# Output stage: the final residual add moved from a Pool tensor add into an accumulating DMA onto the `t_pm` ring, with new store and reuse semaphores

A Trainium2 kernel in raw Bass, reviewed for correctness before it was run.

## The reference

~~~python
import numpy as np
import jax
import jax.numpy as jnp
def _softmax(x, axis=-1):
    return jax.nn.softmax(x, axis=axis)
def _gelu(x):
    return jax.nn.gelu(x, approximate=True)
def _silu(x):
    return jax.nn.silu(x)
def _sigmoid(x):
    return jax.nn.sigmoid(x)
def _layernorm(x, axis=-1, eps=1e-5):
    m = jnp.mean(x, axis=axis, keepdims=True)
    v = jnp.var(x, axis=axis, keepdims=True)
    return (x - m) / jnp.sqrt(v + eps)
def _scatter_add(tgt, idx, src, axis=0):
    return tgt.at[idx].add(src)
def _segment_sum(src, seg, n):
    return jax.ops.segment_sum(src, seg, n)
kernel_name = 'mk_metaformer_d1_conv_nchw96_209364'
def setup_inputs(seed: int = 0):
    np.random.seed(seed)
    _w = jnp.asarray
    def _rec_inputs():
        import jax
        import jax.numpy as jnp
        _gk = jax.random.key(seed)
        x = -0.0003483 + 1 * jax.random.normal(jax.random.fold_in(_gk, 1), (16, 96, 96, 96), jnp.float32)
        return x
    x = _rec_inputs()
    def _L0_conv_setup():
        import jax, jax.numpy as jnp
        import numpy as np
        K = 3
        def _unfold(x, k):
            n, c, H, W = x.shape
            Lh, Lw = (H // k, W // k)
            p = x.reshape(n, c, Lh, k, Lw, k)
            p = p.transpose(0, 2, 4, 1, 3, 5)
            return p.reshape(n, Lh * Lw, c, k, k)
        def _fold(p, n, Lh, Lw, ch, k):
            p = p.reshape(n, Lh, Lw, ch, k, k)
            p = p.transpose(0, 3, 1, 4, 2, 5)
            return p.reshape(n, ch, Lh * k, Lw * k)
        def _forward(x, w_mask, w_i1, b_i1, w_i2, b_i2, w_l1, b_l1, w_l2, b_l2, w_conv):
            n, c, H, W = x.shape
            k = K
            Lh, Lw = (H // k, W // k)
            L = Lh * Lw
            NL = n * L
            patches = _unfold(x, k).reshape(NL, c, k, k)
            x_norm = jnp.sqrt((patches ** 2).sum(axis=1))
            w_norm = jnp.sqrt((w_mask ** 2).sum(axis=1))
            y = jnp.einsum('ncij,vc->nvij', patches, w_mask)
            y = y / (x_norm[:, None] * w_norm[None, :, None, None])
            flat = y.reshape(NL, -1)
            idx = jnp.argmax(flat, axis=1)
            max_sim = jnp.take_along_axis(flat, idx[:, None], axis=1)
            max_ch = idx // (k * k)
            max_col = idx % (k * k)
            sim_map_max = jnp.take_along_axis(y, jnp.broadcast_to(max_ch[:, None, None, None], (NL, 1, k, k)), axis=1).reshape(NL, k * k)
            x_flat = patches.reshape(NL, c, k * k)
            max_act = jnp.take_along_axis(x_flat, jnp.broadcast_to(max_col[:, None, None], (NL, c, 1)), axis=2)[:, :, 0]
            vc_vec = w_mask[max_ch]
            integrate = max_act * max_sim + vc_vec * (1.0 - max_sim)
            inp = jnp.concatenate([integrate, sim_map_max], axis=1)
            h = jax.nn.leaky_relu(inp @ w_i1.T + b_i1, 0.2)
            vcs = jnp.tanh(h @ w_i2.T + b_i2)
            h1 = jax.nn.relu(vcs @ w_l1.T + b_l1)
            h2 = h1 @ w_l2.T + b_l2
            h2 = h2.reshape(NL, c // k, k, k)
            out_p = jnp.einsum('ncij,oc->noij', h2, w_conv)
            return _fold(out_p, n, Lh, Lw, c, k)
        key = jax.random.key(seed)
        ks = jax.random.split(key, 12)
        n, ch, res, k, vc = (16, 96, 96, 3, 512)
        c_in = ch // k
        l1_out = c_in * k * k
        s = 0.05
        return {'x': jax.random.normal(ks[0], (n, ch, res, res), jnp.float32), 'w_mask': jax.random.normal(ks[1], (vc, ch), jnp.float32) * s, 'w_i1': jax.random.normal(ks[2], (ch * 3, ch + k * k), jnp.float32) * s, 'b_i1': jnp.zeros((ch * 3,), jnp.float32), 'w_i2': jax.random.normal(ks[3], (ch, ch * 3), jnp.float32) * s, 'b_i2': jnp.zeros((ch,), jnp.float32), 'w_l1': jax.random.normal(ks[4], (l1_out // 2, ch), jnp.float32) * s, 'b_l1': jnp.zeros((l1_out // 2,), jnp.float32), 'w_l2': jax.random.normal(ks[5], (l1_out, l1_out // 2), jnp.float32) * s, 'b_l2': jnp.zeros((l1_out,), jnp.float32), 'w_conv': jax.random.normal(ks[6], (ch, c_in), jnp.float32) * s}
    _L0_conv_all = _L0_conv_setup()
    _L0_conv_in = {k: v for k, v in _L0_conv_all.items() if k in ('w_mask', 'w_i1', 'b_i1', 'w_i2', 'b_i2', 'w_l1', 'b_l1', 'w_l2', 'b_l2', 'w_conv', )}
    del _L0_conv_all
    def _L0_ffn_setup():
        import jax, jax.numpy as jnp
        import numpy as np
        def _float_quantize(x, exp_bits, man_bits):
            bias = 2 ** (exp_bits - 1) - 1
            _, e = jnp.frexp(x)
            e = e - 1
            e = jnp.maximum(e, 1 - bias)
            scale = jnp.exp2((e - man_bits).astype(x.dtype))
            q = jnp.round(x / scale) * scale
            max_val = jnp.asarray((2.0 - 2.0 ** (-man_bits)) * 2.0 ** bias, x.dtype)
            q = jnp.where(jnp.abs(q) > max_val, jnp.sign(q) * jnp.inf, q)
            return jnp.where(x == 0, jnp.zeros_like(x), q)
        EXP_MUL, MAN_MUL = (5, 2)
        EXP_ACC, MAN_ACC = (5, 10)
        q_mul = lambda x: _float_quantize(x, EXP_MUL, MAN_MUL)
        q_acc = lambda x: _float_quantize(x, EXP_ACC, MAN_ACC)
        def _qlinear(x, W, b):
            y = q_acc(jnp.einsum('bsk,nk->bsn', q_mul(x), q_mul(W)))
            return q_acc(y + q_mul(b))
        key = jax.random.key(seed)
        ks = jax.random.split(key, 5)
        n_embd, hidden = (96, 4 * 96)
        B, S = (16, 4096)
        s_in = 1.0 / np.sqrt(n_embd)
        s_h = 1.0 / np.sqrt(hidden)
        return {'x': jax.random.normal(ks[0], (B, S, n_embd), jnp.float32), 'W1': jax.random.normal(ks[1], (hidden, n_embd), jnp.float32) * s_in, 'b1': jax.random.normal(ks[2], (hidden,), jnp.float32) * s_in, 'W2': jax.random.normal(ks[3], (n_embd, hidden), jnp.float32) * s_h, 'b2': jax.random.normal(ks[4], (n_embd,), jnp.float32) * s_h}
    _L0_ffn_all = _L0_ffn_setup()
    _L0_ffn_in = {k: v for k, v in _L0_ffn_all.items() if k in ('W1', 'b1', 'W2', 'b2', )}
    del _L0_ffn_all
    return {
        "x": x,
        "L0_conv_w_mask": _L0_conv_in["w_mask"],
        "L0_conv_w_i1": _L0_conv_in["w_i1"],
        "L0_conv_b_i1": _L0_conv_in["b_i1"],
        "L0_conv_w_i2": _L0_conv_in["w_i2"],
        "L0_conv_b_i2": _L0_conv_in["b_i2"],
        "L0_conv_w_l1": _L0_conv_in["w_l1"],
        "L0_conv_b_l1": _L0_conv_in["b_l1"],
        "L0_conv_w_l2": _L0_conv_in["w_l2"],
        "L0_conv_b_l2": _L0_conv_in["b_l2"],
        "L0_conv_w_conv": _L0_conv_in["w_conv"],
        "L0_ffn_W1": _L0_ffn_in["W1"],
        "L0_ffn_b1": _L0_ffn_in["b1"],
        "L0_ffn_W2": _L0_ffn_in["W2"],
        "L0_ffn_b2": _L0_ffn_in["b2"],
    }
def reference(x, L0_conv_w_mask, L0_conv_w_i1, L0_conv_b_i1, L0_conv_w_i2, L0_conv_b_i2, L0_conv_w_l1, L0_conv_b_l1, L0_conv_w_l2, L0_conv_b_l2, L0_conv_w_conv, L0_ffn_W1, L0_ffn_b1, L0_ffn_W2, L0_ffn_b2):
    import jax
    import jax.numpy as jnp
    def _L0_conv_ref(x, w_mask, w_i1, b_i1, w_i2, b_i2, w_l1, b_l1, w_l2, b_l2, w_conv):
        import jax, jax.numpy as jnp
        import numpy as np
        K = 3
        def _unfold(x, k):
            n, c, H, W = x.shape
            Lh, Lw = (H // k, W // k)
            p = x.reshape(n, c, Lh, k, Lw, k)
            p = p.transpose(0, 2, 4, 1, 3, 5)
            return p.reshape(n, Lh * Lw, c, k, k)
        def _fold(p, n, Lh, Lw, ch, k):
            p = p.reshape(n, Lh, Lw, ch, k, k)
            p = p.transpose(0, 3, 1, 4, 2, 5)
            return p.reshape(n, ch, Lh * k, Lw * k)
        def _forward(x, w_mask, w_i1, b_i1, w_i2, b_i2, w_l1, b_l1, w_l2, b_l2, w_conv):
            n, c, H, W = x.shape
            k = K
            Lh, Lw = (H // k, W // k)
            L = Lh * Lw
            NL = n * L
            patches = _unfold(x, k).reshape(NL, c, k, k)
            x_norm = jnp.sqrt((patches ** 2).sum(axis=1))
            w_norm = jnp.sqrt((w_mask ** 2).sum(axis=1))
            y = jnp.einsum('ncij,vc->nvij', patches, w_mask)
            y = y / (x_norm[:, None] * w_norm[None, :, None, None])
            flat = y.reshape(NL, -1)
            idx = jnp.argmax(flat, axis=1)
            max_sim = jnp.take_along_axis(flat, idx[:, None], axis=1)
            max_ch = idx // (k * k)
            max_col = idx % (k * k)
            sim_map_max = jnp.take_along_axis(y, jnp.broadcast_to(max_ch[:, None, None, None], (NL, 1, k, k)), axis=1).reshape(NL, k * k)
            x_flat = patches.reshape(NL, c, k * k)
            max_act = jnp.take_along_axis(x_flat, jnp.broadcast_to(max_col[:, None, None], (NL, c, 1)), axis=2)[:, :, 0]
            vc_vec = w_mask[max_ch]
            integrate = max_act * max_sim + vc_vec * (1.0 - max_sim)
            inp = jnp.concatenate([integrate, sim_map_max], axis=1)
            h = jax.nn.leaky_relu(inp @ w_i1.T + b_i1, 0.2)
            vcs = jnp.tanh(h @ w_i2.T + b_i2)
            h1 = jax.nn.relu(vcs @ w_l1.T + b_l1)
            h2 = h1 @ w_l2.T + b_l2
            h2 = h2.reshape(NL, c // k, k, k)
            out_p = jnp.einsum('ncij,oc->noij', h2, w_conv)
            return _fold(out_p, n, Lh, Lw, c, k)
        return _forward(x, w_mask, w_i1, b_i1, w_i2, b_i2, w_l1, b_l1, w_l2, b_l2, w_conv)
    def _L0_ffn_ref(x, W1, b1, W2, b2):
        import jax, jax.numpy as jnp
        import numpy as np
        def _float_quantize(x, exp_bits, man_bits):
            bias = 2 ** (exp_bits - 1) - 1
            _, e = jnp.frexp(x)
            e = e - 1
            e = jnp.maximum(e, 1 - bias)
            scale = jnp.exp2((e - man_bits).astype(x.dtype))
            q = jnp.round(x / scale) * scale
            max_val = jnp.asarray((2.0 - 2.0 ** (-man_bits)) * 2.0 ** bias, x.dtype)
            q = jnp.where(jnp.abs(q) > max_val, jnp.sign(q) * jnp.inf, q)
            return jnp.where(x == 0, jnp.zeros_like(x), q)
        EXP_MUL, MAN_MUL = (5, 2)
        EXP_ACC, MAN_ACC = (5, 10)
        q_mul = lambda x: _float_quantize(x, EXP_MUL, MAN_MUL)
        q_acc = lambda x: _float_quantize(x, EXP_ACC, MAN_ACC)
        def _qlinear(x, W, b):
            y = q_acc(jnp.einsum('bsk,nk->bsn', q_mul(x), q_mul(W)))
            return q_acc(y + q_mul(b))
        h = jax.nn.relu(_qlinear(x, W1, b1))
        y = _qlinear(h, W2, b2)
        return y
    def _gn(v, G=32, eps=1e-5):
        B_, C_, H_, W_ = v.shape
        g = v.reshape(B_, G, C_ // G, H_, W_)
        m = jnp.mean(g, axis=(2, 3, 4), keepdims=True)
        s = jnp.var(g, axis=(2, 3, 4), keepdims=True)
        return ((g - m) / jnp.sqrt(s + eps)).reshape(v.shape)
    def _ln_c(v, eps=1e-6):
        m = jnp.mean(v, axis=1, keepdims=True)
        s = jnp.var(v, axis=1, keepdims=True)
        return (v - m) / jnp.sqrt(s + eps)
    def _ln_t(v, eps=1e-5):
        m = jnp.mean(v, axis=-1, keepdims=True)
        s = jnp.var(v, axis=-1, keepdims=True)
        return (v - m) / jnp.sqrt(s + eps)
    def _to_tokens(v):
        B_, C_, H_, W_ = v.shape
        return v.reshape(B_, C_, H_ * W_).transpose(0, 2, 1)
    def _from_tokens(t, like):
        B_, C_, H_, W_ = like.shape
        return t.transpose(0, 2, 1).reshape(B_, C_, H_, W_)
    x = x + _L0_conv_ref(_ln_c(x), L0_conv_w_mask, L0_conv_w_i1, L0_conv_b_i1, L0_conv_w_i2, L0_conv_b_i2, L0_conv_w_l1, L0_conv_b_l1, L0_conv_w_l2, L0_conv_b_l2, L0_conv_w_conv)
    t = _to_tokens(x)
    t = t + _L0_ffn_ref(_ln_t(t), L0_ffn_W1, L0_ffn_b1, L0_ffn_W2, L0_ffn_b2)
    x = _from_tokens(t, x)
    return x
_drawn_inputs = setup_inputs
def setup_inputs(seed=0):
    import zlib
    import numpy as np
    out = dict(_drawn_inputs(seed))
    spreads = {'L0_conv_b_i1': (0.0, 0.33),
     'L0_conv_b_i2': (0.0, 0.268),
     'L0_conv_b_l1': (0.0, 0.1),
     'L0_conv_b_l2': (0.0, 0.1)}
    factors = {}
    for name, (base, spread) in spreads.items():
        noise = np.random.default_rng([zlib.crc32(name.encode()), seed]).standard_normal(out[name].shape)
        drawn = base * np.exp(spread * noise) if base else spread * noise
        out[name] = jnp.asarray(drawn.astype(out[name].dtype))
    for name, factor in factors.items():
        out[name] = (out[name] * factor).astype(out[name].dtype)
    return out
~~~

## The kernel before

This version passed the check below.

Parts that the change does not touch are left out, as marked.

~~~python
from contextlib import ExitStack
import concourse.bass as bass
from concourse import mybir
ALU = mybir.AluOpType
ACT = mybir.ActivationFunctionType
AX_X = mybir.AxisListType.X
F32 = mybir.dt.float32
F32R = mybir.dt.float32r
F16 = mybir.dt.float16
F8 = mybir.dt.float8e5
I32 = mybir.dt.int32
U32 = mybir.dt.uint32
P = 128
C = 96
J = 9
V = 512
NH = 3
H1 = 144
HA = 112
HB = H1 - HA
CC = 32
HID = 384
JC = J * C
JP = J * P
JM = JC + J + 1
HALF = [(0, 5), (5, 9)]
GROUPS = [(0, 2), (2, 4), (4, 6), (6, 8), (8, 9)]
NG = len(GROUPS)
NC = 9
TOK = JP // 3
QUARTIC = (-0.6773455142974854, 0.9603146314620972, -3.18097186088562, 2.961082935333252)
LOAD, SPLIT, MATCH, SELECT, PICK, MIX, INPUT, HIDDEN, CONV, NORM, FFN, FFN2, STORE = range(13)
RING = 8
def build(nc, x_cm, x_pm, w_mask, w_i1t, b_i1, w_i2t, b_i2, w_l1t, b_l1, w_l2, b_l2, w_convt,
          w_1t, b_1, w_2t, b_2, out):
    NT = x_cm.shape[0]
    SLOTS = NT + STORE
    x_rows = x_pm.rearrange("t p (j c) -> (t p j) c", c=C)
    with ExitStack() as ctx:
        def sb(name, shape, dt=F32):
            return ctx.enter_context(nc.sbuf_tensor(name, shape, dt))
        def sem(name):
            return ctx.enter_context(nc.semaphore(name))
        proto_rows = nc.dram_tensor("proto_rows", [V, 2 * C], F32, kind="Internal").ap()
        y_ps = [ctx.enter_context(nc.psum_tensor(f"y_ps{b}", [P, 2, 512], F32)) for b in range(2)]
        bank = [ctx.enter_context(nc.psum_tensor(f"bank{b}", [P, 512], F32)) for b in range(4)]
# ... lines 47 to 49 left out
        iota_j = sb("iota_j", [P, J])
        row_base = sb("row_base", [P, NT])
        iota_i = sb("iota_i", [P, J + NT], I32)
        proto = sb("proto", [P, 4, 2 * C])
        proto_t = sb("proto_t", [C, V])
# ... lines 55 to 82 left out
        wst = sb("wst", [P, 4, 6])
        wmv = sb("wmv", [P, 4, 2])
        wss = sb("wss", [P, 4])
        wrs = sb("wrs", [P, 4])
        wtmp = sb("wtmp", [P, 4])
        wtmp2 = sb("wtmp2", [P, 4])
        xc = [sb(f"xc{b}", [C, JP]) for b in range(2)]
        xh = [sb(f"xh{b}", [C, JP], F32R) for b in range(2)]
        xl = [sb(f"xl{b}", [C, JP], F32R) for b in range(2)]
        xp = [sb(f"xp{b}", [P, JC]) for b in range(RING)]
        best_y = [sb(f"best_y{b}", [P, J]) for b in range(2)]
        stats = [sb(f"stats{b}", [P, J, 6]) for b in range(2)]
        m_dif = sb("m_dif", [P, J])
        m_sq = sb("m_sq", [P, J])
        x_sums = [sb(f"x_sums{b}", [P, J, 2]) for b in range(RING)]
        mean_t = [sb(f"mean_t{b}", [P, J]) for b in range(2)]
        sq_junk = sb("sq_junk", [P, JC])
        va = [sb(f"va{b}", [P, 4 * J]) for b in range(2)]
        ra = [sb(f"ra{b}", [P, 4 * J]) for b in range(RING)]
        eps = sb("eps", [P, 2 * J])
        r_t = sb("r_t", [P, 4 * J])
        r_u = sb("r_u", [P, 4 * J])
        r_v = sb("r_v", [P, 4 * J])
        r1 = sb("r1", [P, 4 * J])
        cosj = sb("cosj", [P, J])
        top = [sb(f"top{b}", [P, 8]) for b in range(4)]
        top_j = sb("top_j", [P, 8], U32)
        one_j = sb("one_j", [P, J])
        junk_mean = sb("junk_mean", [P, J])
        junk_rstd = sb("junk_rstd", [P, J])
        x_index = [sb(f"x_index{b}", [P, 1], U32) for b in range(2)]
        sel_mean = [sb(f"sel_mean{b}", [P, 1]) for b in range(2)]
        sel_rstd = [sb(f"sel_rstd{b}", [P, 1]) for b in range(2)]
        xsel = [sb(f"xsel{b}", [P, C]) for b in range(2)]
        xn = [sb(f"xn{b}", [P, C]) for b in range(4)]
        xnt = sb("xnt", [C, P])
        top_v = sb("top_v", [P, 8])
        w_index = [sb(f"w_index{b}", [P, 8], U32) for b in range(2)]
        wsel = [sb(f"wsel{b}", [P, 2 * C]) for b in range(2)]
        prod = sb("prod", [P, JC])
        t_dev = [sb(f"t_dev{b}", [P, JC]) for b in range(2)]
        simraw = sb("simraw", [P, J])
        rest = [sb(f"rest{b}", [P, 1]) for b in range(2)]
        wterm = sb("wterm", [P, C])
        mix_in = [sb(f"mix_in{b}", [P, C + J + 1]) for b in range(2)]
        mix_t = sb("mix_t", [C + J + 1, P])
        hid = sb("hid", [C, NH * P])
        vcs = sb("vcs", [C + 1, P])
        h1f = sb("h1f", [HA + 1, 2, P])
        h1h = sb("h1h", [HA + 1, 2, P], F32R)
        h1l = sb("h1l", [HA + 1, P], F32R)
        t_pm = [sb(f"t_pm{b}", [P, JC]) for b in range(RING)]
        tq = [sb(f"tq{b}", [P, JC], F16) for b in range(2)]
        tqt = [sb(f"tqt{b}", [C, JP], F16) for b in range(2)]
        y16 = sb("y16", [P, NH, 3, TOK + 8], F16)
        h16 = sb("h16", [P, NH, J, P + 8], F16)
        h8 = [sb(f"h8{b}", [P, NH, JP], F8) for b in range(2)]
        z16 = sb("z16", [P, JC], F16)
        zb = sb("zb", [P, JC], F16)
        o_pm = [sb(f"o_pm{b}", [P, JC]) for b in range(2)]
        s_mask = sem("prototypes_loaded")
        s_setup = sem("setup_loaded")
        s_pool0 = sem("pool_constants")
        s_dve0 = sem("dve_constants")
        s_comb = sem("comb_copied")
        s_apart = sem("waits_apart")
        s_pe0 = sem("pe_constants")
        s_tab = sem("proto_rows_stored")
        s_xc = [sem(f"xc_loaded{b}") for b in range(2)]
        s_xp = [sem(f"xp_loaded{b}") for b in range(RING)]
        s_xh = sem("xh_ready")
        s_xl = sem("xl_ready")
        s_y = sem("y_filled")
        s_yd = sem("y_drained")
        s_dve = sem("dve_step")
        s_xi = sem("x_index_ready")
        s_xg = [sem(f"xsel_gathered{b}") for b in range(2)]
        s_xn = sem("xn_ready")
        s_xnf = sem("xnt_filled")
        s_xnt = sem("xnt_ready")
        s_ys = sem("ysel_filled")
        s_wi = sem("w_index_ready")
        s_wg = [sem(f"wsel_gathered{b}") for b in range(2)]
        s_pr = sem("prod_ready")
        s_prd = sem("prod_used")
        s_mi = sem("mix_in_ready")
        s_mf = sem("mix_t_filled")
        s_mt = sem("mix_t_ready")
        s_i1 = sem("i1_filled")
        s_hid = sem("hid_ready")
        s_i2 = sem("i2_filled")
        s_vcs = sem("vcs_ready")
        s_l1 = sem("l1_filled")
        s_h1h = sem("h1h_ready")
        s_h1l = sem("h1l_ready")
        s_h1s = sem("h1h_low_part_ready")
        s_cv = sem("conv_filled")
        s_t = sem("t_ready")
        s_mean = sem("mean_t_ready")
        s_sq = sem("sq_t_ready")
        s_rest = sem("rest_ready")
        s_wt = sem("wterm_ready")
        s_rt = sem("root_ready")
        s_dev = sem("t_dev_ready")
        s_tq = sem("tq_ready")
        s_tf = sem("tqt_filled")
        s_tt = sem("tqt_ready")
        s_f1 = sem("ffn1_filled")
        s_y16 = sem("y16_ready")
        s_h16 = sem("h16_ready")
        s_h8 = sem("h8_ready")
        s_f2 = sem("ffn2_filled")
        s_z = sem("z16_ready")
        s_zb = sem("zb_ready")
        s_o = sem("out_ready")
        s_os = [sem(f"out_stored{b}") for b in range(2)]
        block = ctx.enter_context(nc.Block())
        class Run:
            def __init__(self, eng):
                self.eng = eng
            def live(self, s, stage):
                return 0 <= s - stage < NT
            def wait(self, sem, value):
                if value > 0:
                    self.eng.wait_ge(sem, value)
            def landed(self, sems, t):
                n = len(sems)
                self.wait(sems[t % n], 16 * (t // n + 1))
            def apart(self):
                self.eng.sem_inc(s_apart, 1)
            def slots(self, body):
                for s in range(SLOTS):
                    body(s)
        class Steps:
            def __init__(self, run, n):
                self.run, self.n, self.kept = run, n, {}
            def done(self, name, ins):
                ins.then_inc(s_dve, 1)
                self.n += 1
                self.kept[name] = self.n
            def need(self, name):
                self.run.wait(s_dve, self.kept[name])
        N_SETUP = 22
        POOL_A = 5
        POOL0 = 14
        N_DVE0 = 13
        @block.sync
        def _(sp):
            sp.dma_start(proto[:, :, 0:C], w_mask.rearrange("(p q) c -> p q c", q=4)).then_inc(s_mask, 16)
            for dst, src in [
                (i1_w[0:C + J, :], w_i1t), (i1_w[C + J:C + J + 1, :], b_i1),
                (i2_w[:], w_i2t.rearrange("(q k) n -> k q n", q=NH)), (i2_b[:], b_i2),
            ]:
                sp.dma_start(dst, src).then_inc(s_setup, 16)
            sp.wait_ge(s_pool0, 2)
            sp.dma_start(l1_w[0:C, 0, 0:HA], w_l1t[:, 0:HA]).then_inc(s_setup, 16)
            sp.dma_start(l1_w[C:C + 1, 0, 0:HA], b_l1[:, 0:HA]).then_inc(s_setup, 16)
            for i in range(3):
                sp.dma_start(l1_w[0:C, 1, HB * i:HB * (i + 1)], w_l1t[:, HA:]).then_inc(s_setup, 16)
                sp.dma_start(l1_w[C:C + 1, 1, HB * i:HB * (i + 1)], b_l1[:, HA:]).then_inc(s_setup, 16)
            sp.wait_ge(s_dve0, 1)
            sp.dma_start(proto_rows.rearrange("(p q) c -> p q c", q=4), proto[:]).then_inc(s_tab, 16)
            run = Run(sp)
            def slot(s):
                if run.live(s, LOAD):
                    t = s
                    run.wait(s_xh, t - 1)
                    run.wait(s_xl, t - 1)
                    sp.dma_start(xc[t % 2][:], x_cm[t]).then_inc(s_xc[t % 2], 16)
                if run.live(s, SPLIT):
                    t = s - SPLIT
                    run.wait(s_t, 2 * (t - RING + 1))
                    sp.dma_start(xp[t % RING][:], x_pm[t]).then_inc(s_xp[t % RING], 16)
                if run.live(s, STORE):
                    t = s - STORE
                    run.wait(s_o, t + 1)
                    sp.dma_start(out[t], o_pm[t % 2][:]).then_inc(s_os[t % 2], 16)
            run.slots(slot)
            for b in range(2):
                sp.wait_ge(s_os[b], 16 * (NT // 2))
            sp.wait_ge(s_tab, 16)
        @block.gpsimd
        def _(pool):
            done = [0]
            def step(ins):
                ins.then_inc(s_pool0, 1)
                done[0] += 1
                pool.wait_ge(s_pool0, done[0])
            step(pool.memset(l1_w[:], 0.0))
            step(pool.memset(l1_w[C:C + 1, 0, HA:], 1.0))
            step(pool.memset(ident[:], 0.0))
            step(pool.affine_select(out=ident[:], in_=ident[:], compare_op=ALU.not_equal, fill=1.0, base=0,
                                    pattern=[[-1, P]], channel_multiplier=1))
            step(pool.memset(comb[:], 0.0))
            assert done[0] == POOL_A
            step(pool.iota(iota_i[:, 0:J], pattern=[[1, J]], base=0, channel_multiplier=0))
            step(pool.iota(iota_i[:, J:], pattern=[[JP, NT]], base=0, channel_multiplier=J))
            for b in range(2):
                step(pool.memset(mix_in[b][:, C + J:], 1.0))
                step(pool.memset(tq[b][:], 0.0))
            for b in range(2):
                step(pool.memset(va[b][:], 1.0))
            step(pool.memset(vcs[C:C + 1, :], 1.0))
            assert done[0] == POOL0
            pool.wait_ge(s_tab, 16)
            run = Run(pool)
            def gather_x(s):
                if run.live(s, SELECT):
                    t = s - SELECT
                    run.wait(s_xi, t + 1)
                    run.wait(s_xn, t - 1)
                    run.apart()
                    pool.indirect_dma_start(
                        out=xsel[t % 2][:], out_offset=None, in_=x_rows,
                        in_offset=bass.IndirectOffsetOnAxis(ap=x_index[t % 2][:, 0:1], axis=0)).then_inc(s_xg[t % 2], 16)
            def lock(s):
                if run.live(s, MATCH) or run.live(s, NORM):
                    run.wait(s_rt, s - MATCH + 1)
            def t_norm(s):
                if run.live(s, NORM):
                    t = s - NORM
                    run.wait(s_dev, t + 1)
                    run.wait(s_tf, 2 * (t - 1))
                    run.apart()
                    pool.tensor_tensor(
                        tq[t % 2][:].bitcast(F8).rearrange("p (j c b) -> p j c b", j=J, b=2)[:, :, :, 1],
                        t_dev[t % 2][:].rearrange("p (j c) -> p j c", c=C),
                        ra[(s - MATCH) % RING][:, 3 * J:4 * J].unsqueeze(2).to_broadcast([P, J, C]), ALU.mult,
                        saturate=False).then_inc(s_tq, 1)
            def t_center(s):
                if run.live(s, CONV):
                    t = s - CONV
                    run.wait(s_mean, t + 1)
                    run.wait(s_t, 2 * (t + 1))
                    run.wait(s_tq, t - 1)
                    pool.tensor_tensor(
                        t_dev[t % 2][:].rearrange("p (j c) -> p j c", c=C),
                        t_pm[t % RING][:].rearrange("p (j c) -> p j c", c=C),
                        mean_t[t % 2][:].unsqueeze(2).to_broadcast([P, J, C]), ALU.subtract).then_inc(s_dev, 1)
            def product(s):
                if run.live(s, MIX):
                    t = s - MIX
                    run.landed(s_wg, t)
                    run.wait(s_prd, t)
                    pool.tensor_tensor(
                        prod[:].rearrange("p (j c) -> p j c", c=C),
                        xp[t % RING][:].rearrange("p (j c) -> p j c", c=C),
                        wsel[t % 2][:, C:2 * C].unsqueeze(1).to_broadcast([P, J, C]),
                        ALU.mult).then_inc(s_pr, 1)
            def output(s):
                if run.live(s, STORE):
                    t = s - STORE
                    run.wait(s_zb, t + 1)
                    run.wait(s_t, 2 * (t + 1))
                    run.landed(s_os, t - 2)
                    pool.tensor_tensor(o_pm[t % 2][:], t_pm[t % RING][:], zb[:], ALU.add).then_inc(s_o, 1)
            def low_x(s):
                if run.live(s, SPLIT):
                    t = s - SPLIT
                    run.landed(s_xc, t)
                    run.wait(s_xh, t + 1)
                    run.wait(s_y, NG * (t - 1))
                    pool.tensor_tensor(xl[t % 2][:], xc[t % 2][:], xh[t % 2][:].bitcast(F32),
                                       ALU.subtract).then_inc(s_xl, 1)
            def low_h(s):
                if run.live(s, HIDDEN):
                    t = s - HIDDEN
                    run.wait(s_h1h, t + 1)
                    run.wait(s_cv, 2 * t)
                    pool.tensor_tensor(h1l[:], h1f[:, 0, :], h1h[:, 0, :].bitcast(F32), ALU.subtract).then_inc(s_h1l, 1)
            def gather_w(s):
                if run.live(s, PICK):
                    t = s - PICK
                    run.wait(s_wi, t + 1)
                    run.wait(s_mi, t - 1)
                    run.wait(s_pr, t - 1)
                    run.apart()
                    pool.indirect_dma_start(
                        out=wsel[t % 2][:], out_offset=None, in_=proto_rows,
                        in_offset=bass.IndirectOffsetOnAxis(ap=w_index[t % 2][:, 0:1], axis=0)).then_inc(s_wg[t % 2], 16)
            def slot(s):
                lock(s)
                t_norm(s)
                gather_x(s)
                t_center(s)
                product(s)
                output(s)
                low_x(s)
                low_h(s)
                gather_w(s)
            run.slots(slot)
        @block.scalar
        def _(act):
            run = Run(act)
            for dst, src in [
                (l2_w[:, :, 0:HA], w_l2.rearrange("(c j) k -> c j k", j=J)[:, :, 0:HA]),
                *[(l2_w[:, :, HA + 1 + HB * i:HA + 1 + HB * (i + 1)],
                   w_l2.rearrange("(c j) k -> c j k", j=J)[:, :, HA:]) for i in range(3)],
                (l2_b[:], b_l2), (conv_w[:], w_convt),
                (f1_f[:], w_1t), (f1_bf[:], b_1), (f2_f[:], w_2t.rearrange("(q k) n -> k q n", q=NH)),
                (f2_bf[:], b_2.to_broadcast([P, C])),
            ]:
                act.dma_start(dst, src).then_inc(s_setup, 16)
            for n in range(4):
                k, (j0, j1) = n // 2, HALF[n % 2]
                rows = HA + 1 if k == 0 else 3 * HB
                act.wait_ge(s_pe0, 5 + n)
                act.wait_ge(s_pool0, POOL_A)
                act.copy(comb[0:rows, k, j0 * C:j1 * C], bank[n][0:rows, 0:(j1 - j0) * C]).then_inc(s_comb, 1)
            def ffn1_out(s, k):
                if run.live(s, FFN):
                    t = s - FFN
                    q, r = k // 3, k % 3
                    run.wait(s_f1, NC * t + k + 1)
                    run.wait(s_h16, NH * (t - 1) + q + 1)
                    act.copy(y16[:, q, r, 0:TOK], bank[0][:, 0:TOK]).then_inc(s_y16, 1)
            def hidden8(s, stage, q):
                if run.live(s, stage):
                    t = s - stage
                    run.wait(s_h16, NH * t + q + 1)
                    run.wait(s_f2, 2 * (t - 1))
                    run.apart()
                    act.activation(h8[t % 2][:, q, :].rearrange("p (j l) -> p j l", l=P), h16[:, q, :, 0:P], ACT.Copy,
                                   saturate=False).then_inc(s_h8, 1)
# ... lines 407 to 420 left out
            def squares(s, js):
                if run.live(s, CONV):
                    t = s - CONV
                    for j in js:
                        if j == 0:
                            run.wait(s_dev, t + 1)
                            run.wait(s_rt, s - MATCH)
                            run.apart()
                        ins = act.activation(sq_junk[:, j * C:(j + 1) * C], t_dev[t % 2][:, j * C:(j + 1) * C],
                                             ACT.Square, accum_out=va[(s + 1) % 2][:, J + j:J + j + 1])
# ... lines 431 to 450 left out
            def high(s):
                if run.live(s, SPLIT):
                    t = s - SPLIT
                    run.landed(s_xc, t)
                    run.wait(s_y, NG * (t - 1))
                    act.copy(xh[t % 2][:], xc[t % 2][:]).then_inc(s_xh, 1)
# ... lines 457 to 466 left out
            def weighted(s):
                if run.live(s, MIX):
                    t = s - MIX
                    run.landed(s_wg, t)
                    run.wait(s_rest, t + 1)
                    run.wait(s_mi, t)
# ... lines 473 to 509 left out
        def _(pe):
# ... lines 511 to 576 left out
            def ffn2(s, n):
                if run.live(s, FFN2):
# ... lines 579 to 581 left out
                    run.wait(s_h8, NH * (t + 1))
                    run.apart()
                    for j in range(j0, j1):
                        for q in range(NH):
# ... lines 586 to 682 left out
        def _(dve):
            run = Run(dve)
            def rsqrt_seed(va, ra, u):
                yield dve.tensor_scalar(u.bitcast(I32), va.bitcast(I32), 1, None, ALU.logical_shift_right)
                yield dve.tensor_scalar(ra.bitcast(I32), u.bitcast(I32), -1.0, float(0x5F3759DF),
                                        ALU.mult, ALU.add)
            def newton(va, ra, u, w):
                yield dve.tensor_tensor(u, ra, ra, ALU.mult)
                yield dve.scalar_tensor_tensor(w, u, -0.5, va, ALU.mult, ALU.mult)
                yield dve.scalar_tensor_tensor(ra, w, 1.5, ra, ALU.add, ALU.mult)
            once = [0]
            def step(ins):
# ... lines 695 to 701 left out
            step(dve.tensor_tensor(wtmp[:], wmv[:, :, 0], wmv[:, :, 0], ALU.mult))
            step(dve.tensor_tensor(wtmp2[:], wtmp[:], wmv[:, :, 1], ALU.add))
            step(dve.tensor_scalar(wss[:], wtmp2[:], float(C), None, ALU.mult))
            for ins in rsqrt_seed(wss[:], wrs[:], wtmp[:]):
# ... lines 706 to 738 left out
            dve.wait_ge(s_comb, 4)
            step(dve.tensor_reduce(comb_sum[:], comb[:, :, 0:JC].rearrange("k h (j c) -> k h j c", c=C), AX_X, ALU.add))
            step(dve.tensor_scalar(comb[:, :, JC:JC + J], comb_sum[:], 1.0 / C, None, ALU.mult))
            step(dve.tensor_copy(comb_hi[:], comb[:]))
            dve.tensor_tensor(comb_lo[:], comb[:, 0, :], comb_hi[:, 0, :].bitcast(F32), ALU.subtract)
# ... lines 744 to 754 left out
            def cos(s):
                if run.live(s, SELECT):
                    t = s - SELECT
                    run.wait(s_rt, t + 1)
                    run.wait(s_yd, NG * (t + 1))
                    steps.done("top", dve.tensor_tensor_reduce(cosj[:], best_y[t % 2][:], ra[t % RING][:, 0:J], 1.0, -3e38,
                                                               ALU.mult, ALU.max, top[t % 4][:, 0:1]))
            def best_j(s):
                if run.live(s, SELECT):
                    t = s - SELECT
                    steps.need("top")
                    run.apart()
                    steps.done("top_j", dve.max_index(top_j[:], top[t % 4][:], cosj[:]))
            def index(s):
                if run.live(s, SELECT):
                    t = s - SELECT
                    steps.need("top_j")
                    dve.tensor_tensor(x_index[t % 2][:], top_j[:, 0:1], row_base[:, t:t + 1], ALU.add).then_inc(s_xi, 1)
            def one_hot(s):
                if run.live(s, SELECT):
                    steps.need("top_j")
                    steps.done("one", dve.tensor_scalar(one_j[:], iota_j[:], top_j[:, 0:1], None, ALU.is_equal))
            def pick_mean(s):
                if run.live(s, SELECT):
                    t = s - SELECT
                    steps.need("one")
                    dve.tensor_tensor_reduce(junk_mean[:], one_j[:], x_sums[t % RING][:, :, 0], 0.5, 0.0, ALU.mult, ALU.add,
                                             sel_mean[t % 2][:])
            def pick_root(s):
                if run.live(s, SELECT):
                    t = s - SELECT
                    steps.done("sel", dve.tensor_tensor_reduce(
                        junk_rstd[:], one_j[:], ra[t % RING][:, 2 * J:3 * J], 1.0, 0.0, ALU.mult, ALU.add, sel_rstd[t % 2][:]))
            def low_part(s):
                if run.live(s, CONV):
                    run.wait(s_h1h, s - CONV + 1)
                    dve.tensor_tensor(h1h[0:HB, 1, :], h1f[0:HB, 1, :], h1h[0:HB, 1, :].bitcast(F32),
                                      ALU.subtract).then_inc(s_h1s, 1)
            def x_dif(s):
                if run.live(s, MATCH):
                    st = stats[(s - MATCH) % 2]
                    steps.need("x")
                    steps.done("dif", dve.tensor_tensor(m_dif[:], st[:, :, 1], st[:, :, 4], ALU.subtract))
            def x_sum(s):
                if run.live(s, MATCH):
                    t = s - MATCH
                    st = stats[t % 2]
                    steps.done("sum", dve.tensor_tensor(x_sums[t % RING][:], st[:, :, 1:3], st[:, :, 4:6], ALU.add))
            def x_sq(s):
                if run.live(s, MATCH):
                    steps.need("dif")
                    steps.done("sq", dve.scalar_tensor_tensor(m_sq[:], m_dif[:], C / 4.0, m_dif[:], ALU.mult, ALU.mult))
            def x_norm(s):
                if run.live(s, MATCH):
                    t = s - MATCH
                    steps.need("sq")
                    steps.done("norm", dve.tensor_tensor(va[s % 2][:, 0:J], x_sums[t % RING][:, :, 1], m_sq[:], ALU.add))
            def variances(s):
                if run.live(s, MATCH) or run.live(s, NORM):
                    if run.live(s, MATCH):
                        steps.need("norm")
                    if run.live(s, NORM):
                        run.wait(s_sq, s - NORM + 1)
                        run.apart()
                    steps.done("va", dve.scalar_tensor_tensor(va[s % 2][:, 2 * J:], va[s % 2][:, 0:2 * J], 1.0 / C, eps[:],
                                                              ALU.mult, ALU.add))
            def mix_sims(s):
                if run.live(s, INPUT):
                    t = s - INPUT
                    steps.need("sim")
                    dve.tensor_tensor(mix_in[t % 2][:, C:C + J], simraw[:], ra[t % RING][:, 0:J],
                                      ALU.mult).then_inc(s_prd, 1)
            def mix_row(s):
                if run.live(s, INPUT):
                    t = s - INPUT
                    run.wait(s_wt, t + 1)
                    dve.scalar_tensor_tensor(mix_in[t % 2][:, 0:C], xn[t % 4][:], top[t % 4][:, 0:1], wterm[:],
                                             ALU.mult, ALU.add).then_inc(s_mi, 1)
            def remainder(s):
                if run.live(s, MIX):
                    t = s - MIX
                    dve.tensor_scalar(rest[t % 2][:], top[t % 4][:, 0:1], -1.0, 1.0, ALU.mult, ALU.add).then_inc(s_rest, 1)
            def normed_x(s):
                if run.live(s, PICK):
                    t = s - PICK
                    run.landed(s_xg, t)
                    steps.need("sel")
                    dve.tensor_scalar(xn[t % 4][:], xsel[t % 2][:], sel_mean[t % 2][:, 0:1], sel_rstd[t % 2][:, 0:1],
                                      ALU.subtract, ALU.mult).then_inc(s_xn, 1)
            def ffn2_bias(s):
                if run.live(s, STORE):
                    t = s - STORE
                    run.wait(s_z, 2 * (t + 1))
                    run.wait(s_o, t)
                    dve.tensor_tensor(zb[:], z16[:], f2_b[:].rearrange("p j c -> p (j c)"), ALU.add).then_inc(s_zb, 1)
            def root(s, k):
                if run.live(s, MATCH) or run.live(s, NORM):
                    v, r = va[s % 2], ra[(s - MATCH) % RING]
                    if k == 0:
                        steps.need("va")
                        steps.done("guess", dve.tensor_scalar(r_t[:].bitcast(I32), v[:].bitcast(I32), -0.5, float(0x5F1A56BF),
                                                              ALU.mult, ALU.add))
                    if k == 1:
                        steps.need("guess")
                        steps.done("square", dve.tensor_tensor(r_u[:], r_t[:], r_t[:], ALU.mult))
                    if k == 2:
                        steps.need("square")
                        steps.done("w", dve.tensor_tensor(r_v[:], r_u[:], v[:], ALU.mult))
                    if k == 3:
                        steps.need("w")
                        steps.done("first", dve.scalar_tensor_tensor(r_u[:], r_v[:], QUARTIC[0], r_v[:], ALU.add, ALU.mult))
                    if k == 4:
                        steps.done("second", dve.scalar_tensor_tensor(r1[:], r_v[:], QUARTIC[2], r_v[:], ALU.add, ALU.mult))
                    if k == 5:
                        steps.need("first")
                        steps.done("part", dve.scalar_tensor_tensor(r_t[:], r_u[:], QUARTIC[1], r_t[:], ALU.add, ALU.mult))
                    if k == 6:
                        steps.need("part")
                        dve.scalar_tensor_tensor(r[:], r1[:], QUARTIC[3], r_t[:], ALU.add, ALU.mult).then_inc(s_rt, 1)
            def y_max(s, g):
                if run.live(s, MATCH):
                    t = s - MATCH
                    n = NG * t + g
                    j0, j1 = GROUPS[g]
                    run.wait(s_y, n + 1)
                    dve.tensor_reduce(best_y[t % 2][:, j0:j1], y_ps[n % 2][:, 0:j1 - j0, :], AX_X,
                                      ALU.max).then_inc(s_yd, 1)
            def x_stats(s, js):
                if run.live(s, SPLIT):
                    t = s - SPLIT
                    for j in js:
                        if j == 0:
                            run.landed(s_xp, t)
                        ins = dve.bn_stats(stats[t % 2][:, j, :], xp[t % RING][:, j * C:(j + 1) * C])
                    if js[-1] == J - 1:
                        steps.done("x", ins)
            def ffn_bias(s, stage, q):
                if run.live(s, stage):
                    t = s - stage
                    run.wait(s_y16, NC * t + 3 * (q + 1))
                    dve.tensor_scalar(h16[:, q, :, 0:P], y16[:, q, :, 0:TOK], f1_b[:, q:q + 1], 0.0, ALU.add,
                                      ALU.max).then_inc(s_h16, 1)
            def residual(s, n):
                if run.live(s, CONV):
                    t = s - CONV
                    j0, j1 = HALF[n]
                    run.wait(s_cv, 2 * t + n + 1)
                    dve.tensor_tensor(t_pm[t % RING][:, j0 * C:j1 * C], bank[2 + n][:, 0:(j1 - j0) * C],
                                      xp[t % RING][:, j0 * C:j1 * C], ALU.add).then_inc(s_t, 1)
            def t_mean(s):
                if run.live(s, CONV):
                    t = s - CONV
                    dve.scalar_tensor_tensor(mean_t[t % 2][:], x_sums[t % RING][:, :, 0], 0.5,
                                             bank[3][:, JC - HALF[1][0] * C:JC - HALF[1][0] * C + J],
                                             ALU.mult, ALU.add).then_inc(s_mean, 1)
            def best_v(s):
                if run.live(s, PICK):
                    run.wait(s_ys, s - PICK + 1)
                    run.apart()
                    steps.done("top_v", dve.max(top_v[:], bank[3][:]))
            def v_index(s):
                if run.live(s, PICK):
                    t = s - PICK
                    steps.need("top_v")
                    run.apart()
                    dve.max_index(w_index[t % 2][:], top_v[:], bank[3][:]).then_inc(s_wi, 1)
            def sims(s):
                if run.live(s, MIX):
                    run.wait(s_pr, s - MIX + 1)
                    steps.done("sim", dve.tensor_reduce(
                        simraw[:], prod[:].rearrange("p (j c) -> p j c", c=C), AX_X, ALU.add))
            def slot(s):
                cos(s)
                low_part(s)
                x_dif(s)
                x_sum(s)
                best_j(s)
                x_sq(s)
                index(s)
                x_norm(s)
                ffn2_bias(s)
                mix_sims(s)
                one_hot(s)
                variances(s)
                mix_row(s)
                normed_x(s)
                root(s, 0)
                pick_mean(s)
                root(s, 1)
                pick_root(s)
                root(s, 2)
                root(s, 3)
                remainder(s)
                root(s, 4)
                root(s, 5)
                root(s, 6)
                residual(s, 0)
                y_max(s, 0)
                residual(s, 1)
                t_mean(s)
                ffn_bias(s, FFN2, 2)
                y_max(s, 1)
                x_stats(s, [0, 1, 2])
                ffn_bias(s, FFN, 0)
                y_max(s, 2)
                ffn_bias(s, FFN, 1)
                best_v(s)
# ... lines 962 to 969 left out
def kernel(x, L0_conv_w_mask, L0_conv_w_i1, L0_conv_b_i1, L0_conv_w_i2, L0_conv_b_i2, L0_conv_w_l1,
# ... lines 971 to 978 left out
    arrays = {
        "x_cm": v.transpose(0, 2, 1, 4, 6, 3, 5).reshape(-1, C, JP),
        "x_pm": v.transpose(0, 2, 3, 5, 4, 6, 1).reshape(-1, P, JC),
        "w_mask": L0_conv_w_mask,
        "w_i1t": np.asarray(L0_conv_w_i1).T, "b_i1": np.asarray(L0_conv_b_i1).reshape(1, -1),
# ... lines 984 to 992 left out
    args = [nc.dram_tensor(k, a.shape, mybir.dt.from_np(a.dtype), kind="ExternalInput").ap()
            for k, a in arrays.items()]
    nt = arrays["x_pm"].shape[0]
    args.append(nc.dram_tensor("out", (nt, P, JC), F32, kind="ExternalOutput").ap())
# ... lines 997 to 1001 left out
~~~

## The change

The last step of each tile adds the FFN result `zb` to the token tile `t_pm`. Instead of computing that sum on Pool into a separate `o_pm` buffer, the kernel now issues a DMA with `accum_op=ALU.add` from `zb` onto `t_pm[t % RING]` and stores `t_pm` directly. This takes a two-input elementwise pass off Pool and frees both `o_pm` buffers. Completion is counted in two alternating `s_o` semaphores and eight `s_os` semaphores, one per ring slot, and the DVE waits on `s_os` before it refills a slot.

~~~diff
--- before.py
+++ after.py
@@ -138,9 +138,8 @@
         h16 = sb("h16", [P, NH, J, P + 8], F16)
         h8 = [sb(f"h8{b}", [P, NH, JP], F8) for b in range(2)]
         z16 = sb("z16", [P, JC], F16)
         zb = sb("zb", [P, JC], F16)
-        o_pm = [sb(f"o_pm{b}", [P, JC]) for b in range(2)]
         s_mask = sem("prototypes_loaded")
         s_setup = sem("setup_loaded")
         s_pool0 = sem("pool_constants")
         s_dve0 = sem("dve_constants")
@@ -193,10 +192,10 @@
         s_h8 = sem("h8_ready")
         s_f2 = sem("ffn2_filled")
         s_z = sem("z16_ready")
         s_zb = sem("zb_ready")
-        s_o = sem("out_ready")
-        s_os = [sem(f"out_stored{b}") for b in range(2)]
+        s_o = [sem(f"t_pm_out{b}") for b in range(2)]
+        s_os = [sem(f"out_stored{b}") for b in range(RING)]
         block = ctx.enter_context(nc.Block())
         class Run:
             def __init__(self, eng):
                 self.eng = eng
@@ -254,13 +253,13 @@
                     run.wait(s_t, 2 * (t - RING + 1))
                     sp.dma_start(xp[t % RING][:], x_pm[t]).then_inc(s_xp[t % RING], 16)
                 if run.live(s, STORE):
                     t = s - STORE
-                    run.wait(s_o, t + 1)
-                    sp.dma_start(out[t], o_pm[t % 2][:]).then_inc(s_os[t % 2], 16)
+                    run.landed(s_o, t)
+                    sp.dma_start(out[t], t_pm[t % RING][:]).then_inc(s_os[t % RING], 16)
             run.slots(slot)
-            for b in range(2):
-                sp.wait_ge(s_os[b], 16 * (NT // 2))
+            for b in range(RING):
+                sp.wait_ge(s_os[b], 16 * (NT // RING))
             sp.wait_ge(s_tab, 16)
         @block.gpsimd
         def _(pool):
             done = [0]
@@ -333,10 +332,11 @@
                 if run.live(s, STORE):
                     t = s - STORE
                     run.wait(s_zb, t + 1)
                     run.wait(s_t, 2 * (t + 1))
-                    run.landed(s_os, t - 2)
-                    pool.tensor_tensor(o_pm[t % 2][:], t_pm[t % RING][:], zb[:], ALU.add).then_inc(s_o, 1)
+                    run.wait(s_dev, t + 1)
+                    run.apart()
+                    pool.dma_start(t_pm[t % RING][:], zb[:], accum_op=ALU.add).then_inc(s_o[t % 2], 16)
             def low_x(s):
                 if run.live(s, SPLIT):
                     t = s - SPLIT
                     run.landed(s_xc, t)
@@ -844,9 +844,9 @@
             def ffn2_bias(s):
                 if run.live(s, STORE):
                     t = s - STORE
                     run.wait(s_z, 2 * (t + 1))
-                    run.wait(s_o, t)
+                    run.landed(s_o, t - 1)
                     dve.tensor_tensor(zb[:], z16[:], f2_b[:].rearrange("p j c -> p (j c)"), ALU.add).then_inc(s_zb, 1)
             def root(s, k):
                 if run.live(s, MATCH) or run.live(s, NORM):
                     v, r = va[s % 2], ra[(s - MATCH) % RING]
@@ -898,8 +898,10 @@
                 if run.live(s, CONV):
                     t = s - CONV
                     j0, j1 = HALF[n]
                     run.wait(s_cv, 2 * t + n + 1)
+                    if n == 0:
+                        run.landed(s_os, t - RING)
                     dve.tensor_tensor(t_pm[t % RING][:, j0 * C:j1 * C], bank[2 + n][:, 0:(j1 - j0) * C],
                                       xp[t % RING][:, j0 * C:j1 * C], ALU.add).then_inc(s_t, 1)
             def t_mean(s):
                 if run.live(s, CONV):
~~~

## The check

The check is the build for the chip, then a run in the instruction-level simulator with its race detector on. The run must end, and the outputs must be finite and agree with the reference within bounds. The ways it can end:

A. it passes
B. a data race: two accesses to the same memory (SBUF, PSUM or DRAM) that nothing orders, a PSUM bank conflict among them
C. a semaphore race: a wait that different increments can meet, or an increment or clear that is not ordered with a wait and can change what the wait sees
D. deadlock or hang: instructions wait on each other for ever, whether the build finds the cycle, the simulator stops, or the run times out
E. NaN or inf turns up in an output or on the way
F. wrong values: finite, but they differ from the reference by more than the check allows
G. a read of memory that was never written or still holds another tile's data, or an access out of bounds
H. the build refuses the kernel: no space, an operand or instruction that the hardware rules do not allow, or a check of the builder such as low-precision accumulation
I. the chip stops the program with an error

## The review, before the run

**`t_pm` before the accumulate.** The visible writer is `residual` on DVE (slot t+8). The visible readers are `t_center` on Pool (slot t+8) and the store. The accumulating DMA reads and writes the tile in place in slot t+12, so both earlier accesses must be closed. `run.wait(s_t, 2 * (t + 1))` covers the two DVE writes. The new `run.wait(s_dev, t + 1)` covers Pool's own read; program order alone would not order a DMA behind a Pool instruction. `squares` and `t_norm` read `t_dev`, not `t_pm`. No omitted part appears to need `t_pm`.

**`t_pm` to the store.** SP waits `run.landed(s_o, t)`, that is `s_o[t % 2] >= 16*(t//2+1)`. Pool adds 16 to `s_o[t % 2]`, so the full count is required. These two DMAs are on different queues and have no order here except such a wait, and it is present.

**`t_pm` reuse.** `residual(t)` with n == 0 waits `run.landed(s_os, t - RING)`. For t < 8 the value is 16*(-1+1) = 0 and the wait is skipped. For t = 8 it is `s_os[0] >= 16`, the store of tile 0. The n == 1 half follows on the same engine. The store implies `s_o`, which implies the accumulate and `t_center`.

**`zb`.** There is one buffer. DVE waits `run.landed(s_o, t - 1)` before rewriting it; at t = 0 the value is 16*(-1+1) = 0. The DMA's read of `zb` has finished by then.

**Semaphore counts.** On one `s_o[b]`, tiles t and t+2 never overlap: DMA t+2 needs `s_zb` t+3, and before that DVE waited for t and t+1. On one `s_os[b]`, store t+8 needs `residual(t+8)`, which waited for store t. NT = 16·32·32/128 = 128, so the closing waits are 16·16 = 256 on each of eight semaphores, which covers all 128 stores. The kernel uses about 74 semaphores.

**Ordering lost.** `s_o` used to be incremented by a Pool instruction, which also told DVE that the Pool work before it was finished. A DMA completion does not say that. Each buffer that Pool reads and DVE rewrites therefore needs another chain:
- `mean_t[t % 2]`: `t_center` → `s_dev` → `squares` → `s_sq` → `variances` in slot t+9, before `t_mean` in slot t+10.
- `ra`: `t_norm` → `s_tq` → transpose and FFN → `s_z` in `ffn2_bias`, before the ring returns eight slots later.
- `x_index`: `landed(s_xg, t)` in `normed_x`. `w_index`: `s_wg` → `s_pr` → `sims`.
- `prod` has `s_pr`/`s_prd`; `wsel` has `s_mi` and `s_pr`.

None of these needs the old `s_o`. The dropped Pool wait on `s_os` protected only `o_pm`.

**Deadlock.** DVE slot s waits for the store of tile s-16 (SP slot s-4) and for the accumulate of tile s-13 (Pool slot s-1). SP slot s waits for Pool slot s. Every such edge goes to an earlier slot or to earlier work in the same slot, so there is no cycle.

**DMA legality and numerics.** `zb` is F16 and `t_pm` is F32, so the DMA both casts and accumulates. The Trainium skill's page "DMA: Bandwidth & Descriptors" ties each feature to GpSimd, which issues it here. That page does not state that the two may be combined. Rows are 864 elements, below its 2048-element CCE limit. Both sides are plain [128, 864] tiles, and no destination element is named twice. F16 widens exactly to F32, so the sum should match the old Pool add. SBUF use falls.

**Least trust:** `pool.dma_start(t_pm[t % RING][:], zb[:], accum_op=ALU.add)`, for cast plus accumulate in one transfer. The second doubt is the ordering that `s_o` used to carry into code not shown.

A 0.77, B 0.06, C 0.02, D 0.02, E 0.01, F 0.04, G 0.01, H 0.06, I 0.01

Forecast: A.

## The result

The version passed the check.

## An earlier try

An earlier version of this change failed with a semaphore race:

~~~text
SemaphoreRace: DVE (I-45995) waits for semaphore $166 out_stored0 >= 944, which can be met by SP (I-929) (incremented it to 944) and also by SP (I-933) (incremented it to 960): on hardware the wait may pass after either.
~~~

From that version to this one:

~~~diff
--- before.py
+++ after.py
@@ -188,19 +188,19 @@
         s_tt = sem("tqt_ready")
         s_f1 = sem("ffn1_filled")
         s_y16 = sem("y16_ready")
         s_h16 = sem("h16_ready")
         s_h8 = sem("h8_ready")
         s_f2 = sem("ffn2_filled")
         s_z = sem("z16_ready")
         s_zb = sem("zb_ready")
         s_o = [sem(f"t_pm_out{b}") for b in range(2)]
-        s_os = [sem(f"out_stored{b}") for b in range(2)]
+        s_os = [sem(f"out_stored{b}") for b in range(RING)]
         block = ctx.enter_context(nc.Block())
         class Run:
             def __init__(self, eng):
                 self.eng = eng
             def live(self, s, stage):
                 return 0 <= s - stage < NT
             def wait(self, sem, value):
                 if value > 0:
                     self.eng.wait_ge(sem, value)
@@ -249,22 +249,22 @@
                     run.wait(s_xl, t - 1)
                     sp.dma_start(xc[t % 2][:], x_cm[t]).then_inc(s_xc[t % 2], 16)
                 if run.live(s, SPLIT):
                     t = s - SPLIT
                     run.wait(s_t, 2 * (t - RING + 1))
                     sp.dma_start(xp[t % RING][:], x_pm[t]).then_inc(s_xp[t % RING], 16)
                 if run.live(s, STORE):
                     t = s - STORE
                     run.landed(s_o, t)
-                    sp.dma_start(out[t], t_pm[t % RING][:]).then_inc(s_os[t % 2], 16)
+                    sp.dma_start(out[t], t_pm[t % RING][:]).then_inc(s_os[t % RING], 16)
             run.slots(slot)
-            for b in range(2):
-                sp.wait_ge(s_os[b], 16 * (NT // 2))
+            for b in range(RING):
+                sp.wait_ge(s_os[b], 16 * (NT // RING))
             sp.wait_ge(s_tab, 16)
         @block.gpsimd
         def _(pool):
             done = [0]
             def step(ins):
                 ins.then_inc(s_pool0, 1)
                 done[0] += 1
                 pool.wait_ge(s_pool0, done[0])
             step(pool.memset(l1_w[:], 0.0))
~~~

## Why

The tile count follows from the input shape: 16·32·32 patches in tiles of 128 give NT = 128. With the printed stage order, CONV is 8 and STORE is 12.

**Reuse of a `t_pm` slot.** The store of tile t reads `t_pm[t % RING]`, and `residual(t + 8)` writes it again. The line `run.landed(s_os, t - RING)` orders the two. The earlier try shows that two semaphores are too few for it, since the two versions differ only in `s_os`.

With two semaphores, `residual(124)` waited for `s_os[0] >= 16*(116//2 + 1)` = 944, the value in the report. Store 116 is the 59th even store and brings the count to 944. Store 118 brings it to 960. DVE reaches this wait in slot 132, while SP issues store 118 in slot 130, and nothing holds that store back until the wait has passed. Increments of 118 could therefore fill in for missing ones of 116, and DVE would overwrite a tile still being read.

With eight semaphores the same wait is `s_os[4] >= 240`. Store 116 is the fifteenth store on `s_os[4]`. The sixteenth is store 124, which waits for accumulate 124. That accumulate waits `run.wait(s_t, 2 * (t + 1))`, which `residual(124)` itself must increment. Only one store can meet the wait.

By the visible code four semaphores would also do for this wait (not run). The next store on the same semaphore would be t-4. Its accumulate is issued by Pool in slot t+8, behind `t_center` of that slot, which waits `run.wait(s_t, 2 * (t + 1))` and so for `residual(t)`.

**Accumulate to store.** The accumulate adds 16 to `s_o[t % 2]`, and SP waits `run.landed(s_o, t)`. Two semaphores are enough here because the accumulates run one after another. `ffn2_bias(t + 1)` waits `run.landed(s_o, t - 1)` with its own t, that is, for accumulate t. Accumulate t+2 needs the still later `s_zb`, so it starts only after accumulate t has landed, and its increments cannot stand in for missing ones.

**The single `zb`.** The same wait in `ffn2_bias` keeps DVE from rewriting `zb` while the DMA reads it. Without that wait, DVE could write the next tile into bytes being read (not run).

**In-place write against `t_center`.** Pool reads `t_pm` in `t_center` and later issues the accumulate onto it. `run.wait(s_dev, t + 1)` orders the two. Pool has already waited `run.wait(s_dev, t + 1)` for the same tile in `t_norm`, in slot t+9, before it issues the accumulate in slot t+12. By the visible code the new wait is therefore redundant; removal was not run.

**End of the run.** SP waits for 16·(128 // 8) = 256 on each of eight semaphores, which covers all 128 stores.

**Numbers and legality.** `zb` is F16 and `t_pm` is F32, so one transfer casts and adds. The build took it and the outputs were within bounds. Bit equality with the former Pool add is not shown.

**Not settled.** The report names a late wait, although the same lines run in earlier trips too. One reading fits the numbers. While loads run, DVE's `run.landed(s_xp, t)` in `x_stats` ties it to loads that SP issued after those stores. The last load is in slot 128, after store 115, so tile 124 is the first whose wait is uncovered. How the detector counts this is not shown.

## On a chip

The pass leaves open whether a chip performs cast and accumulate correctly in one SBUF-to-SBUF transfer. The Trainium skill's page "DMA: Bandwidth & Descriptors" gives each feature to GpSimd but does not state the combination, and no run on a chip is shown.

## The review in hindsight

The forecast was right. The deciding step for reuse was "On one `s_os[b]`, store t+8 needs `residual(t+8)`, which waited for store t." That is exactly the property the earlier try lacked, where stores 116 and 118 shared a semaphore and nothing made 118 wait for 116 to land or for `residual(124)`. The matching step for `s_o`, "DMA t+2 needs `s_zb` t+3, and before that DVE waited for t and t+1", explains why two semaphores suffice there.

The search for orderings that the old Pool increment of `s_o` used to carry was also well aimed, since a DMA's increment does not by itself say that Pool's earlier instructions have finished.

The least trust went to cast plus accumulate, a doubt the pages could not close; the build and the run closed it for the simulator. There is one small gap. The review argued that eight semaphores are enough but did not work out that two would fail, so it does not show how few would do.

It also credits the new `run.wait(s_dev, t + 1)` with ordering Pool's read, without noting that `t_norm` on Pool has already made the same wait three slots earlier.

## What to carry to other kernels

When a DMA semaphore guards reuse of a ring, find the next DMA that increments the same semaphore and check that it cannot be issued until the waiter has passed or the awaited DMA has landed. A waiter that lags eight tiles behind may need more semaphores than one in lockstep: here two sufficed for the serialised accumulates, two failed for the stores, and eight passed. When an engine instruction becomes a DMA, also check which orderings its old increment carried for that engine's earlier work.
